# Parameter load split into three transfers, with start-up work on ScalarE, VectorE and TensorE reordered around it

A Trainium2 kernel in raw Bass, reviewed for correctness before it was run.

## The reference

~~~python
import numpy as np
import jax
import jax.numpy as jnp
def _softmax(x, axis=-1):
    return jax.nn.softmax(x, axis=axis)
def _gelu(x):
    return jax.nn.gelu(x, approximate=True)
def _silu(x):
    return jax.nn.silu(x)
def _sigmoid(x):
    return jax.nn.sigmoid(x)
def _layernorm(x, axis=-1, eps=1e-05):
    m = jnp.mean(x, axis=axis, keepdims=True)
    v = jnp.var(x, axis=axis, keepdims=True)
    return (x - m) / jnp.sqrt(v + eps)
def _scatter_add(tgt, idx, src, axis=0):
    return tgt.at[idx].add(src)
def _segment_sum(src, seg, n):
    return jax.ops.segment_sum(src, seg, n)
kernel_name = 'mk_conv_seq_d2_conv_nchw512_r4_376f6e'
def setup_inputs(seed: int=0):
    np.random.seed(seed)
    _w = jnp.asarray
    def _rec_inputs():
        import jax
        import jax.numpy as jnp
        _gk = jax.random.key(seed)
        x = -0.000125 + 0.9999 * jax.random.normal(jax.random.fold_in(_gk, 1), (16, 128, 16, 16), jnp.float32)
        return x
    x = _rec_inputs()
    def _L0_conv_setup():
        import jax, jax.numpy as jnp
        import numpy as np
        NUM_TOPK = 25
        key = jax.random.key(seed)
        ks = jax.random.split(key, 8)
        B, C, H, W = (16, 128, 16, 16)
        E, T = (64, 192)
        s = 0.02
        return {'feat': jax.random.normal(ks[0], (B, C, H, W), jnp.float32), 'text_emb': jax.random.normal(ks[1], (T,), jnp.float32), 'density_w': jax.random.normal(ks[2], (C,), jnp.float32) * s, 'density_b': jnp.zeros((), jnp.float32), 'sparse_w': jax.random.normal(ks[3], (E, C), jnp.float32) * s, 'sparse_b': jnp.zeros((E,), jnp.float32), 'text_w': jax.random.normal(ks[4], (E, T), jnp.float32) * s, 'text_b': jnp.zeros((E,), jnp.float32), 'out_w': jax.random.normal(ks[5], (C, E), jnp.float32) * s, 'out_b': jnp.zeros((C,), jnp.float32)}
    _L0_conv_all = _L0_conv_setup()
    _L0_conv_in = {k: v for k, v in _L0_conv_all.items() if k in ('text_emb', 'density_w', 'density_b', 'sparse_w', 'sparse_b', 'text_w', 'text_b', 'out_w', 'out_b')}
    del _L0_conv_all
    def _L1_conv_setup():
        import jax, jax.numpy as jnp
        import numpy as np
        B, C, H, W = (4, 128, 16, 16)
        CQK = C // 8
        key = jax.random.key(seed)
        ks = jax.random.split(key, 8)
        s = 0.05
        return {'x': jax.random.normal(ks[0], (B, C, H, W), dtype=jnp.float32), 'Wq': jax.random.normal(ks[1], (CQK, C), dtype=jnp.float32) * s, 'bq': jax.random.normal(ks[2], (CQK,), dtype=jnp.float32) * s, 'Wk': jax.random.normal(ks[3], (CQK, C), dtype=jnp.float32) * s, 'bk': jax.random.normal(ks[4], (CQK,), dtype=jnp.float32) * s, 'Wv': jax.random.normal(ks[5], (C, C), dtype=jnp.float32) * s, 'bv': jax.random.normal(ks[6], (C,), dtype=jnp.float32) * s, 'gamma': jax.random.normal(ks[7], (1,), dtype=jnp.float32)}
    _L1_conv_all = _L1_conv_setup()
    _L1_conv_in = {k: v for k, v in _L1_conv_all.items() if k in ('Wq', 'bq', 'Wk', 'bk', 'Wv', 'bv', 'gamma')}
    del _L1_conv_all
    return {'x': x, 'L0_conv_text_emb': _L0_conv_in['text_emb'], 'L0_conv_density_w': _L0_conv_in['density_w'], 'L0_conv_density_b': _L0_conv_in['density_b'], 'L0_conv_sparse_w': _L0_conv_in['sparse_w'], 'L0_conv_sparse_b': _L0_conv_in['sparse_b'], 'L0_conv_text_w': _L0_conv_in['text_w'], 'L0_conv_text_b': _L0_conv_in['text_b'], 'L0_conv_out_w': _L0_conv_in['out_w'], 'L0_conv_out_b': _L0_conv_in['out_b'], 'L1_conv_Wq': _L1_conv_in['Wq'], 'L1_conv_bq': _L1_conv_in['bq'], 'L1_conv_Wk': _L1_conv_in['Wk'], 'L1_conv_bk': _L1_conv_in['bk'], 'L1_conv_Wv': _L1_conv_in['Wv'], 'L1_conv_bv': _L1_conv_in['bv'], 'L1_conv_gamma': _L1_conv_in['gamma']}
def reference(x, L0_conv_text_emb, L0_conv_density_w, L0_conv_density_b, L0_conv_sparse_w, L0_conv_sparse_b, L0_conv_text_w, L0_conv_text_b, L0_conv_out_w, L0_conv_out_b, L1_conv_Wq, L1_conv_bq, L1_conv_Wk, L1_conv_bk, L1_conv_Wv, L1_conv_bv, L1_conv_gamma):
    import jax
    import jax.numpy as jnp
    def _L0_conv_ref(feat, text_emb, density_w, density_b, sparse_w, sparse_b, text_w, text_b, out_w, out_b):
        import jax, jax.numpy as jnp
        import numpy as np
        NUM_TOPK = 25
        B, C, H, W = feat.shape
        density = jax.nn.sigmoid(jnp.einsum('bchw,c->bhw', feat, density_w) + density_b).reshape(B, H * W)
        _, topk_idx = jax.lax.top_k(density, NUM_TOPK)
        feat_flat = feat.reshape(B, C, H * W).transpose(0, 2, 1)
        sparse_feat = jnp.take_along_axis(feat_flat, topk_idx[:, :, None], axis=1)
        text_feat = text_w @ text_emb + text_b
        fused = jnp.einsum('bkc,ec->bke', sparse_feat, sparse_w) + sparse_b + text_feat
        fused = jnp.einsum('bke,ce->bkc', fused, out_w) + out_b
        tensor_flat = feat_flat.at[jnp.arange(B)[:, None], topk_idx].set(fused)
        return tensor_flat.transpose(0, 2, 1).reshape(B, C, H, W)
    def _L1_conv_ref(x, Wq, bq, Wk, bk, Wv, bv, gamma):
        import jax, jax.numpy as jnp
        import numpy as np
        B, C, H, W = (4, 128, 16, 16)
        CQK = C // 8
        b, c, h, w = x.shape
        hw = h * w
        q = jnp.einsum('bchw,dc->bdhw', x, Wq) + bq[None, :, None, None]
        k = jnp.einsum('bchw,dc->bdhw', x, Wk) + bk[None, :, None, None]
        v = jnp.einsum('bchw,dc->bdhw', x, Wv) + bv[None, :, None, None]
        q = q.reshape(b, -1, hw)
        k = k.reshape(b, -1, hw)
        v = v.reshape(b, -1, hw)
        attn = jax.nn.softmax(jnp.einsum('bdi,bdj->bij', q, k), axis=-1)
        out = jnp.einsum('bcj,bij->bci', v, attn).reshape(b, c, h, w)
        return gamma[0] * out + x
    def _gn(v, G=32, eps=1e-05):
        B_, C_, H_, W_ = v.shape
        g = v.reshape(B_, G, C_ // G, H_, W_)
        m = jnp.mean(g, axis=(2, 3, 4), keepdims=True)
        s = jnp.var(g, axis=(2, 3, 4), keepdims=True)
        return ((g - m) / jnp.sqrt(s + eps)).reshape(v.shape)
    def _ln_c(v, eps=1e-06):
        m = jnp.mean(v, axis=1, keepdims=True)
        s = jnp.var(v, axis=1, keepdims=True)
        return (v - m) / jnp.sqrt(s + eps)
    def _ln_t(v, eps=1e-05):
        m = jnp.mean(v, axis=-1, keepdims=True)
        s = jnp.var(v, axis=-1, keepdims=True)
        return (v - m) / jnp.sqrt(s + eps)
    def _to_tokens(v):
        B_, C_, H_, W_ = v.shape
        return v.reshape(B_, C_, H_ * W_).transpose(0, 2, 1)
    def _from_tokens(t, like):
        B_, C_, H_, W_ = like.shape
        return t.transpose(0, 2, 1).reshape(B_, C_, H_, W_)
    x = _L0_conv_ref(x, L0_conv_text_emb, L0_conv_density_w, L0_conv_density_b, L0_conv_sparse_w, L0_conv_sparse_b, L0_conv_text_w, L0_conv_text_b, L0_conv_out_w, L0_conv_out_b)
    x = _L1_conv_ref(x, L1_conv_Wq, L1_conv_bq, L1_conv_Wk, L1_conv_bk, L1_conv_Wv, L1_conv_bv, L1_conv_gamma)
    return x
_drawn_inputs = setup_inputs
def setup_inputs(seed=0):
    import zlib
    import numpy as np
    out = dict(_drawn_inputs(seed))
    spreads = {'L0_conv_sparse_b': (0.0, 0.8),
     'L0_conv_text_b': (0.0, 0.8),
     'L0_conv_out_b': (0.0, 0.274)}
    factors = {'L0_conv_text_emb': 4.519,
     'L0_conv_sparse_w': 4.738,
     'L0_conv_text_w': 4.433,
     'L1_conv_Wq': 8.0,
     'L1_conv_bq': 8.0,
     'L1_conv_Wk': 8.0,
     'L1_conv_bk': 8.0,
     'L1_conv_Wv': 8.0,
     'L1_conv_bv': 8.0}
    for name, (base, spread) in spreads.items():
        noise = np.random.default_rng([zlib.crc32(name.encode()), seed]).standard_normal(out[name].shape)
        drawn = base * np.exp(spread * noise) if base else spread * noise
        out[name] = jnp.asarray(drawn.astype(out[name].dtype))
    for name, factor in factors.items():
        out[name] = (out[name] * factor).astype(out[name].dtype)
    return out
~~~

## The kernel before

This version passed the check below.

~~~python
from contextlib import ExitStack
import concourse.bass as bass
from concourse import mybir
from concourse.alu_op_type import AluOpType as ALU
ACT = mybir.ActivationFunctionType
AX = mybir.AxisListType
F32 = mybir.dt.float32
BF16 = mybir.dt.bfloat16
U32 = mybir.dt.uint32
TOPK = 25
SIGMOID_IS_ONE = 16.635532
SIGMOID_IS_ZERO = -88.72284
TAKEN = -3.0e38
PART_PAIRS = [(0, 1), (0, 2), (0, 0), (1, 0), (2, 0), (1, 1)]
def pairs_of(side, part):
    at = [c for c, pair in enumerate(PART_PAIRS) if pair[side] == part]
    step = at[1] - at[0] if len(at) > 1 else 1
    assert at == list(range(at[0], at[-1] + 1, step))
    return at[0], at[-1] + 1, step, len(at)
def parameter_columns(C, E, T, D):
    widths = [("density_w", 1), ("density_b", 1), ("gamma", 1), ("bv", 1), ("out_b", 1), ("bqk", 1),
              ("wvT", C), ("wqkT", 2 * D), ("outwT", C), ("sparse_w", C), ("sparse_b", 1), ("text_b", 1),
              ("text_wT", 2 * E), ("emb", 2)]
    at, columns = 0, {}
    for name, width in widths:
        columns[name] = slice(at, at + width)
        at += width
    return columns, at
def sparse_fusion_attention(nc, x, params, E, T, D, out):
    B, C, H, W = x.shape
    HW = H * W
    QUAD = 32
    GB = 128 // QUAD
    G = B // GB
    PB = 2
    NP = B // PB
    FP = GB // PB
    JC = HW // 128
    VC = C + 1
    NS = len(PART_PAIRS)
    KP = NS * D
    assert C == 128 and 2 * D == QUAD and B == G * GB and KP + QUAD == 128
    COLS, PAR_COLS = parameter_columns(C, E, T, D)
    PAR_EARLY = COLS["outwT"].start
    x_view = x.rearrange("b c h w -> c b (h w)")
    out_view = out.rearrange("b c h w -> c b (h w)")
    stack_dram = nc.dram_tensor("stack_dram", (G, 2, GB, D, NS, HW), BF16, kind="Internal").ap()
    stack_write = stack_dram.rearrange("g s j d c n -> g s (j d) c n")
    stack_read = stack_dram.rearrange("g s j d c n -> g (d c) (s j) n")
    with ExitStack() as ctx:
        def sb(name, shape, dt=F32):
            return ctx.enter_context(nc.sbuf_tensor(name, shape, dt))
        def sem(name):
            return ctx.enter_context(nc.semaphore(name))
        bank0 = ctx.enter_context(nc.psum_tensor("bank0", [128, 512], F32))
        s_bank = ctx.enter_context(nc.psum_tensor("s_bank", [128, PB, 512], F32))
        t_bank = ctx.enter_context(nc.psum_tensor("t_bank", [128, PB, 512], F32))
        o_bank = ctx.enter_context(nc.psum_tensor("o_bank", [128, PB, 512], F32))
        bank7 = ctx.enter_context(nc.psum_tensor("bank7", [128, 512], F32))
        bank = [bank0[:], s_bank[:, 0], s_bank[:, 1], t_bank[:, 0], t_bank[:, 1],
                o_bank[:, 0], o_bank[:, 1], bank7[:]]
        def block_of(name, rows):
            return par[0:rows, COLS[name]]
        tok = sb("tok", [128, B, HW])
        fused = sb("fused", [128, B, HW])
        par = sb("par", [128, PAR_COLS])
        density_w_col, density_b_col = block_of("density_w", C), block_of("density_b", 128)
        gamma_col, bv_col, out_b_col = block_of("gamma", C), block_of("bv", C), block_of("out_b", C)
        bqk_col = block_of("bqk", 128)
        wvT_raw, wqkT, outwT = block_of("wvT", C), block_of("wqkT", C), block_of("outwT", E)
        sparse_rows = block_of("sparse_w", E)
        sparse_b_col, text_b_col = block_of("sparse_b", E), block_of("text_b", E)
        text_wT, emb_cols = block_of("text_wT", T // 2), block_of("emb", T // 2)
        wvT = sb("wvT", [C, C])
        gbv = sb("gbv", [C, 1])
        fuseT = sb("fuseT", [C, C])
        e_text = sb("e_text", [E, 1])
        e_sum = sb("e_sum", [E, 1])
        c_col = sb("c_col", [C, 1])
        dens_w = sb("dens_w", [C, G, QUAD])
        ident = sb("ident", [128, 128])
        ident16 = sb("ident16", [128, 128], BF16)
        idle_input = sb("idle_input", [128, 512], BF16)
        key_a = sb("key_a", [128, 2, HW])
        key_b = sb("key_b", [128, 2, HW])
        top8 = sb("top8", [128, 8])
        last8 = sb("last8", [128, 8])
        mask = sb("mask", [128, 2, HW], BF16)
        sel = sb("sel", [128, B], BF16)
        rem1 = sb("rem1", [128, 2, HW])
        parts = sb("parts", [128, G, 3, HW], BF16)
        stack = sb("stack", [128, G, 2, GB, HW], BF16)
        val = sb("val", [128, B, JC, VC])
        neg_max = sb("neg_max", [128, 2, PB, JC, 128], BF16)
        ew = sb("ew", [128, 2, PB, JC, HW])
        rsum = sb("rsum", [128, 2, PB, JC])
        att = sb("att", [128, 2, PB, JC, C])
        LOGITS_BANK = [0, 7]
        MASK_BANK = [3, 4, 3, 4, 5, 6, 1, 2]
        PROJECT_BANK = [5, 3, 4, 5]
        VAL_BANK = [0, 7, 0, 7, 7, 6, 7, 7]
        VAL_BANK_FREE = [0, 0, 1, 2, 4, 0, 5, 7]
        IDLE_PRODUCTS = 8
        def queries(b):
            return stack[:, b // GB, 0, b % GB, :]
        def keys_of(b):
            return stack[:, b // GB, 1, b % GB, :]
        def transposed_bank(p):
            return s_bank if p == 1 else t_bank
        def sum_bank(p):
            return s_bank if p == NP - 1 else o_bank
        def back_bank(p, i):
            return bank[0] if p == NP - 1 and i == 1 else bank[7]
        x_in = [sem(f"x_in{i}") for i in range(NP)]
        par_in = [sem("par_in0"), sem("par_in1")]
        idle_ready = sem("idle_ready")
        dve_const = sem("dve_const")
        dens_w_ready = sem("dens_w_ready")
        ident_zero = sem("ident_zero")
        ident_ready = sem("ident_ready")
        ident16_ready = sem("ident16_ready")
        sel_zero = sem("sel_zero")
        sel_ready = sem("sel_ready")
        shift_const = sem("shift_const")
        const_ready = sem("const_ready")
        wvT_ready = sem("wvT_ready")
        fuse_done = sem("fuse_done")
        fuse_ready = sem("fuse_ready")
        text_done = sem("text_done")
        text_ready = sem("text_ready")
        e_text_ready = sem("e_text_ready")
        c_done = sem("c_done")
        c_ready = sem("c_ready")
        logits_done = sem("logits_done")
        keys_ready = sem("keys_ready")
        topk_step = sem("topk_step")
        mask_ready = sem("mask_ready")
        fused_done = sem("fused_done")
        fused_ready = sem("fused_ready")
        bcast_done = sem("bcast_done")
        tok_ready = sem("tok_ready")
        qk_done = sem("qk_done")
        p0_ready = sem("p0_ready")
        r1_ready = sem("r1_ready")
        p1_ready = sem("p1_ready")
        p2_ready = sem("p2_ready")
        parts_out = [sem(f"parts_out{g}") for g in range(G)]
        stack_in = [sem(f"stack_in{g}") for g in range(G)]
        val_done = sem("val_done")
        val_ready = sem("val_ready")
        s_done = sem("s_done")
        max_ready = sem("max_ready")
        row_done = sem("row_done")
        row_ready = sem("row_ready")
        st_done = sem("st_done")
        ew_ready = sem("ew_ready")
        att_done = sem("att_done")
        rsum_ready = sem("rsum_ready")
        att_ready = sem("att_ready")
        back_done = sem("back_done")
        res_ready = sem("res_ready")
        stored = sem("stored")
        block = ctx.enter_context(nc.Block())
        @block.sync
        def _(sp):
            for i in range(NP):
                if i == FP:
                    sp.dma_start(par[:, PAR_EARLY:], params[:, PAR_EARLY:]).then_inc(par_in[1], 16)
                sp.dma_start(tok[:, PB * i:PB * (i + 1), :],
                             x_view[:, PB * i:PB * (i + 1), :]).then_inc(x_in[i], 16)
            def parts_store(g):
                for t in range(3):
                    sp.wait_ge((p0_ready, p1_ready, p2_ready)[t], g + 1)
                    for side in range(2):
                        first, end, step, copies = pairs_of(side, t)
                        sp.dma_start(stack_write[g, side, :, first:end:step, :],
                                     parts[side::2, g, t, :].unsqueeze(1).to_broadcast([GB * D, copies, HW])
                                     ).then_inc(parts_out[g], 16)
            def stack_load(g):
                sp.wait_ge(parts_out[g], 16 * 6)
                sp.dma_start(stack[0:KP, g].rearrange("p s j n -> p (s j) n"), stack_read[g]
                             ).then_inc(stack_in[g], 16)
            for g in range(G):
                parts_store(g)
                stack_load(g)
            for p in range(NP - 1):
                sp.wait_ge(res_ready, p + 1)
                sp.dma_start(out_view[:, PB * p:PB * (p + 1), :],
                             tok[:, PB * p:PB * (p + 1), :]).then_inc(stored, 16)
            for i in range(PB):
                b = PB * (NP - 1) + i
                sp.wait_ge(res_ready, NP + i)
                sp.dma_start(out_view[:, b, :], tok[:, b, :]).then_inc(stored, 16)
            sp.wait_ge(stored, 16 * (NP - 1 + PB))
        @block.gpsimd
        def _(pool):
            pool.memset(sel[:], 0.0).then_inc(sel_zero, 1)
            pool.wait_ge(sel_zero, 1)
            sel_view = sel[:].rearrange("p (g j) -> p g j", j=GB)
            pool.affine_select(out=sel_view, in_=sel_view, compare_op=ALU.not_equal, fill=1.0, base=0,
                               pattern=[[-1, G], [-QUAD, GB]], channel_multiplier=1).then_inc(sel_ready, 1)
            pool.memset(ident[:], 0.0).then_inc(ident_zero, 1)
            pool.wait_ge(ident_zero, 1)
            pool.affine_select(out=ident[:], in_=ident[:], compare_op=ALU.not_equal, fill=1.0, base=0,
                               pattern=[[-1, 128]], channel_multiplier=1).then_inc(ident_ready, 1)
            pool.memset(val[:, :, :, C:VC], 1.0).then_inc(const_ready, 1)
            pool.wait_ge(ident_ready, 1)
            pool.tensor_copy(ident16[:], ident[:]).then_inc(ident16_ready, 1)
            for g in range(G):
                pool.wait_ge(p1_ready, g + 1)
                pool.tensor_tensor(parts[:, g, 2, :], rem1[:, g % 2, :], parts[:, g, 1, :], ALU.subtract
                                   ).then_inc(p2_ready, 1)
        @block.scalar
        def _(act):
            act.dma_start(par[:, 0:PAR_EARLY], params[:, 0:PAR_EARLY]).then_inc(par_in[0], 16)
            act.wait_ge(idle_ready, 1)
            for g in range(G):
                last = act.activation(stack[KP:128, g, 1].rearrange("p j n -> p (j n)").rearrange(
                    "p (k n) -> p k n", k=2), idle_input[KP:128].unsqueeze(1).to_broadcast([128 - KP, 2, 512]),
                    ACT.Exp)
            last.then_inc(shift_const, 1)
            act.wait_ge(fuse_done, 1)
            act.copy(fuseT[:], bank[6][:, 0:C]).then_inc(fuse_ready, 1)
            act.wait_ge(text_done, 1)
            act.activation(e_text[:], bank[5][0:E, 0:1], ACT.Identity, bias=text_b_col).then_inc(e_text_ready, 1)
            act.wait_ge(e_text_ready, 1)
            act.activation(e_sum[:], e_text[:], ACT.Identity, bias=sparse_b_col).then_inc(text_ready, 1)
            act.wait_ge(c_done, 1)
            act.activation(c_col[:], bank[5][:, 0:1], ACT.Identity, bias=out_b_col).then_inc(c_ready, 1)
            act.wait_ge(c_ready, 1)
            def fused_out(i):
                act.wait_ge(fused_done, i + 1)
                act.activation(fused[:, PB * i:PB * (i + 1), :],
                               bank[1 + i % 2].rearrange("p (b n) -> p b n", b=PB),
                               ACT.Identity, bias=c_col[:]).then_inc(fused_ready, 1)
            def first_part(g):
                act.wait_ge(qk_done, g + 1)
                act.activation(parts[:, g, 0, :], bank[PROJECT_BANK[g]][:, 0:HW], ACT.Identity, bias=bqk_col
                               ).then_inc(p0_ready, 1)
            def second_part(g):
                act.wait_ge(r1_ready, g + 1)
                act.copy(parts[:, g, 1, :], rem1[:, g % 2, :]).then_inc(p1_ready, 1)
            def val_out(i):
                if i == 0:
                    act.wait_ge(const_ready, 1)
                act.wait_ge(val_done, i + 1)
                act.copy(val[:, PB * i:PB * (i + 1), :, 0:C],
                         bank[VAL_BANK[i]].rearrange("p (b j n) -> p b j n", b=PB, j=JC)
                         ).then_inc(val_ready, 1)
            def row_out(p):
                act.wait_ge(row_done, p + 1)
                first = PB * p % GB
                act.copy(stack[KP:128, PB * p // GB, 0, first:first + PB, :],
                         bank[0][KP:128].rearrange("p (i n) -> p i n", i=PB)).then_inc(row_ready, 1)
            def exp_step(p, i):
                act.wait_ge(st_done, PB * p + i + 1)
                if p >= 2:
                    act.wait_ge(att_done, PB * (p - 2) + i + 1)
                act.activation(ew[:, p % 2, i], transposed_bank(p)[:, i].rearrange("p (j n) -> p j n", j=JC), ACT.Exp
                               ).then_inc(ew_ready, 1)
            for i in range(3):
                fused_out(i)
            first_part(0)
            second_part(0)
            for i in range(3, NP):
                fused_out(i)
            val_out(0)
            first_part(1)
            val_out(1)
            second_part(1)
            first_part(2)
            val_out(2)
            second_part(2)
            first_part(3)
            val_out(3)
            row_out(0)
            second_part(3)
            val_out(4)
            exp_step(0, 0)
            row_out(1)
            exp_step(0, 1)
            val_out(5)
            exp_step(1, 0)
            exp_step(1, 1)
            val_out(6)
            row_out(2)
            val_out(7)
            for p in range(2, NP):
                exp_step(p, 0)
                exp_step(p, 1)
                if p + 1 < NP:
                    row_out(p + 1)
        @block.vector
        def _(dve):
            steps = [0]
            def chain(ins):
                steps[0] += 1
                ins.then_inc(topk_step, 1)
                dve.wait_ge(topk_step, steps[0])
            dve.memset(idle_input[:], 0.0).then_inc(idle_ready, 1)
            dve.memset(last8[:], TAKEN)
            dve.memset(dens_w[:], 0.0).then_inc(dve_const, 1)
            dve.wait_ge(dve_const, 1)
            dve.wait_ge(par_in[0], 16)
            for g in range(G):
                last = dve.tensor_copy(dens_w[:, g, g:g + 1], density_w_col)
            last.then_inc(dens_w_ready, 1)
            dve.tensor_scalar(wvT[:], wvT_raw, gamma_col, None, ALU.mult)
            dve.tensor_tensor(gbv[:], bv_col, gamma_col, ALU.mult).then_inc(wvT_ready, 1)
            dve.memset(neg_max[:], 0.0).then_inc(shift_const, 1)
            def token_step(i):
                pair = slice(PB * i, PB * (i + 1))
                dve.wait_ge(fused_ready, i + 1)
                dve.wait_ge(bcast_done, i + 1)
                dve.copy_predicated(tok[:, pair, :],
                                    bank[MASK_BANK[i]].rearrange("p (b n) -> p b n", b=PB).bitcast(U32),
                                    fused[:, pair, :]).then_inc(tok_ready, 1)
            def remainder(g):
                dve.wait_ge(p0_ready, g + 1)
                if g >= 2:
                    dve.wait_ge(p2_ready, g - 1)
                dve.scalar_tensor_tensor(out=rem1[:, g % 2, :], in0=bank[PROJECT_BANK[g]][:, 0:HW],
                                         scalar=bqk_col, in1=parts[:, g, 0, :],
                                         op0=ALU.add, op1=ALU.subtract).then_inc(r1_ready, 1)
            def keys_out(h):
                dve.wait_ge(logits_done, h + 1)
                dve.tensor_scalar(key_b[:, h], bank[LOGITS_BANK[h]][:, 0:HW], density_b_col,
                                  SIGMOID_IS_ONE, ALU.add, ALU.min).then_inc(keys_ready, 1)
            def keys_from_below(h):
                dve.wait_ge(keys_ready, h + 1)
                chain(dve.tensor_scalar(key_a[:, h], key_b[:, h], SIGMOID_IS_ZERO, None, ALU.max))
            def top_k_round(h, r):
                keys, free = (key_a, key_b) if r % 2 == 0 else (key_b, key_a)
                chain(dve.max(top8[:], keys[:, h]))
                chain(dve.match_replace(out=free[:, h], in_to_replace=top8[:], in_values=keys[:, h],
                                        imm_value=TAKEN))
            def top_k_last(h):
                chain(dve.max(top8[:], key_b[:, h]))
                chain(dve.tensor_copy(last8[:, 0:TOPK % 8], top8[:, 0:TOPK % 8]))
                chain(dve.match_replace(out=key_a[:, h], in_to_replace=last8[:], in_values=key_b[:, h],
                                        imm_value=TAKEN))
                dve.tensor_scalar(mask[:, h], key_a[:, h], TAKEN, None, ALU.is_equal
                                  ).then_inc(mask_ready, 1)
            def max_step(p):
                dve.wait_ge(s_done, p + 1)
                if p >= 2:
                    dve.wait_ge(row_done, p - 1)
                dve.tensor_reduce(neg_max[:, p % 2, :, :, KP],
                                  s_bank[:].rearrange("p i (c n) -> p i c n", c=JC),
                                  axis=AX.X, op=ALU.max, negate=True).then_inc(max_ready, 1)
            assert TOPK // 8 == 3
            keys_out(0)
            keys_from_below(0)
            for r in range(3):
                top_k_round(0, r)
            top_k_last(0)
            for i in range(FP):
                token_step(i)
            keys_out(1)
            keys_from_below(1)
            top_k_round(1, 0)
            remainder(0)
            top_k_round(1, 1)
            top_k_round(1, 2)
            top_k_last(1)
            for i in range(FP, NP - 1):
                token_step(i)
            remainder(1)
            token_step(NP - 1)
            remainder(2)
            dve.wait_ge(shift_const, 2)
            max_step(0)
            remainder(3)
            max_step(1)
            def norm_step(p, images, n):
                o_all = sum_bank(p)[:].rearrange("p i (c n) -> p i c n", c=JC)
                dve.wait_ge(att_done, PB * p + images.stop)
                if p >= 2:
                    dve.wait_ge(back_done, p - 1)
                dve.reciprocal(rsum[:, p % 2, images, :], o_all[:, images, :, C]).then_inc(rsum_ready, 1)
                dve.wait_ge(rsum_ready, n)
                k = images.stop - images.start
                dve.tensor_tensor(att[:, p % 2, images], o_all[:, images, :, 0:C],
                                  rsum[:, p % 2, images, :].unsqueeze(3).to_broadcast([128, k, JC, C]),
                                  ALU.mult).then_inc(att_ready, 1)
            def result_step(p, images, n):
                at_bank = back_bank(p, images.start)
                dve.wait_ge(back_done, n)
                at = tok[:, PB * p + images.start:PB * p + images.stop, :]
                dve.scalar_tensor_tensor(out=at,
                                         in0=at_bank.rearrange("p (b n) -> p b n", b=PB)[:, images, :],
                                         scalar=gbv[:], in1=at,
                                         op0=ALU.add, op1=ALU.add).then_inc(res_ready, 1)
            both = slice(0, PB)
            dve.wait_ge(wvT_ready, 1)
            for p in range(NP - 1):
                norm_step(p, both, p + 1)
                if p < 2:
                    max_step(p + 2)
                if p == 1:
                    result_step(0, both, 1)
                    max_step(4)
                if p >= 2:
                    if p + 3 < NP:
                        max_step(p + 3)
                    result_step(p - 1, both, p)
            for i in range(PB):
                norm_step(NP - 1, slice(i, i + 1), NP + i)
                if i == 0:
                    result_step(NP - 2, both, NP - 1)
            for i in range(PB):
                result_step(NP - 1, slice(i, i + 1), NP + i)
        @block.tensor
        def _(pe):
            def density(g):
                for j in range(GB):
                    if j % PB == 0:
                        pe.wait_ge(x_in[(GB * g + j) // PB], 16)
                    last = pe.matmul(bank[LOGITS_BANK[min(g, 1)]][QUAD * j:QUAD * (j + 1), 0:HW],
                                     dens_w[:, g, :], tok[:, GB * g + j, :],
                                     start=g < 2, stop=g in (0, G - 1))
                    if g == 0 and j == PB - 1:
                        idle(2)
                if g in (0, G - 1):
                    last.then_inc(logits_done, 1)
            def fuse(i):
                if i >= 2:
                    pe.wait_ge(fused_ready, i - 1)
                pe.matmul(bank[1 + i % 2], fuseT[:],
                          tok[:, PB * i:PB * (i + 1), :].rearrange("p b n -> p (b n)"),
                          start=True, stop=True).then_inc(fused_done, 1)
            def idle(n):
                for _ in range(n):
                    pe.matmul(bank[3], idle_input[:, 0:128], idle_input[:], start=True, stop=True)
            pe.wait_ge(idle_ready, 1)
            idle(IDLE_PRODUCTS)
            pe.wait_ge(dens_w_ready, 1)
            density(0)
            idle(2)
            pe.wait_ge(par_in[1], 16)
            pe.matmul(bank[6][:, 0:C], sparse_rows, outwT, start=True, stop=True).then_inc(fuse_done, 1)
            for t in range(2):
                last = pe.matmul(bank[5][0:E, 0:1], text_wT[:, E * t:E * (t + 1)], emb_cols[:, t:t + 1],
                                 start=t == 0, stop=t == 1)
            last.then_inc(text_done, 1)
            pe.wait_ge(fuse_ready, 1)
            fuse(0)
            pe.wait_ge(text_ready, 1)
            pe.matmul(bank[5][:, 0:1], outwT, e_sum[:], start=True, stop=True).then_inc(c_done, 1)
            density(1)
            fuse(1)
            density(2)
            def broadcast(i):
                if i == 4:
                    pe.wait_ge(r1_ready, 1)
                if i >= 6:
                    pe.wait_ge(fused_ready, i + 1)
                for b in range(PB * i, PB * (i + 1)):
                    last = pe.matmul(bank[MASK_BANK[i]][:, HW * (b % PB):HW * (b % PB + 1)],
                                     sel[:, b:b + 1].to_broadcast([128, 128]), mask[:, min(b // GB, 1)], start=True, stop=True)
                last.then_inc(bcast_done, 1)
            def project(g):
                if g == 0:
                    pe.wait_ge(c_ready, 1)
                pe.wait_ge(tok_ready, FP * (g + 1))
                for j in range(GB):
                    last = pe.matmul(bank[PROJECT_BANK[g]][QUAD * j:QUAD * (j + 1), 0:HW], wqkT,
                                     tok[:, GB * g + j, :], start=True, stop=True)
                last.then_inc(qk_done, 1)
            def values(i):
                if i == 0:
                    pe.wait_ge(keys_ready, 1)
                    pe.wait_ge(wvT_ready, 1)
                if i == 1:
                    pe.wait_ge(keys_ready, 2)
                if VAL_BANK_FREE[i] > 0:
                    pe.wait_ge(val_ready, VAL_BANK_FREE[i])
                pe.wait_ge(tok_ready, i + 1)
                for c in range(PB * JC):
                    last = pe.matmul(bank[VAL_BANK[i]][:, 128 * c:128 * (c + 1)],
                                     tok[:, PB * i + c // JC, 128 * (c % JC):128 * (c % JC + 1)],
                                     wvT[:], start=True, stop=True)
                last.then_inc(val_done, 1)
            def scores(p):
                pe.wait_ge(stack_in[PB * p // GB], 16)
                if p == 0:
                    pe.wait_ge(tok_ready, NP)
                if p == 2:
                    pe.wait_ge(ew_ready, PB * 2)
                if p > 0:
                    pe.wait_ge(max_ready, p)
                for i in range(PB):
                    for c in range(JC):
                        last = pe.matmul(s_bank[:, i, HW * c:HW * (c + 1)],
                                         queries(PB * p + i)[0:KP, 128 * c:128 * (c + 1)],
                                         keys_of(PB * p + i)[0:KP], start=True, stop=True)
                last.then_inc(s_done, 1)
            def shift_rows(p):
                pe.wait_ge(max_ready, p + 1)
                if p == 0:
                    pe.wait_ge(ident16_ready, 1)
                    pe.wait_ge(shift_const, 2)
                    pe.wait_ge(val_ready, 3)
                if p > 0:
                    pe.wait_ge(row_ready, p)
                for i in range(PB):
                    for c in range(JC):
                        at = HW * i + 128 * c
                        last = pe.matmul(bank[0][:, at:at + 128], neg_max[:, p % 2, i, c, :], ident16[:],
                                         start=True, stop=True)
                last.then_inc(row_done, 1)
            def scores_transposed(p):
                pe.wait_ge(row_ready, p + 1)
                if p == 0:
                    pe.wait_ge(r1_ready, 3)
                if p == 1:
                    pe.wait_ge(max_ready, 2)
                if p > 1:
                    pe.wait_ge(ew_ready, PB * p if p > 2 else PB)
                for i in range(PB):
                    for c in range(JC):
                        last = pe.matmul(transposed_bank(p)[:, i, HW * c:HW * (c + 1)],
                                         keys_of(PB * p + i)[:, 128 * c:128 * (c + 1)],
                                         queries(PB * p + i), start=True, stop=True)
                    last.then_inc(st_done, 1)
            def attend(p, i):
                pe.wait_ge(ew_ready, PB * p + i + 1)
                if p == 0 and i == 0:
                    pe.wait_ge(r1_ready, G)
                if p == 0 and i == 1:
                    pe.wait_ge(val_ready, 6)
                if 0 < p < NP - 1:
                    pe.wait_ge(att_ready, p)
                for c in range(JC):
                    for j in range(JC):
                        last = pe.matmul(sum_bank(p)[:, i, HW * c:HW * c + VC],
                                         ew[:, p % 2, i, j, 128 * c:128 * (c + 1)],
                                         val[:, PB * p + i, j, :],
                                         start=j == 0, stop=j == JC - 1)
                last.then_inc(att_done, 1)
            def back(p, images):
                if p == 0:
                    pe.wait_ge(val_ready, NP)
                if p > 0:
                    pe.wait_ge(res_ready, p)
                for i in images:
                    at = back_bank(p, i)
                    for c in range(JC):
                        last = pe.transpose(at[:, HW * i + 128 * c:HW * i + 128 * (c + 1)],
                                            att[:, p % 2, i, c, :], ident[:])
                last.then_inc(back_done, 1)
            pe.wait_ge(sel_ready, 1)
            pe.wait_ge(mask_ready, 1)
            for i in range(FP):
                broadcast(i)
            density(3)
            fuse(2)
            project(0)
            for i in range(3, NP):
                fuse(i)
            pe.wait_ge(mask_ready, 2)
            for i in range(FP, 6):
                broadcast(i)
            values(0)
            for i in range(6, NP):
                broadcast(i)
            project(1)
            values(1)
            project(2)
            values(2)
            project(3)
            scores(0)
            values(3)
            scores(1)
            shift_rows(0)
            values(4)
            scores_transposed(0)
            shift_rows(1)
            values(5)
            scores_transposed(1)
            attend(0, 0)
            attend(0, 1)
            scores(2)
            values(6)
            attend(1, 0)
            shift_rows(2)
            scores(3)
            attend(1, 1)
            scores_transposed(2)
            values(7)
            shift_rows(3)
            pe.wait_ge(att_ready, 1)
            back(0, range(PB))
            for p in range(2, NP):
                if p + 2 < NP:
                    scores(p + 2)
                if 2 < p < NP - 1:
                    scores_transposed(p + 1)
                attend(p, 0)
                if p == 2:
                    scores_transposed(p + 1)
                if p + 2 < NP:
                    shift_rows(p + 2)
                if p < NP - 1:
                    attend(p, 1)
                pe.wait_ge(att_ready, p)
                back(p - 1, range(PB))
            attend(NP - 1, 1)
            for i in range(PB):
                pe.wait_ge(att_ready, NP + i)
                back(NP - 1, range(i, i + 1))
_OUTS = [((16, 128, 16, 16), 'float32')]
def kernel(x, L0_conv_text_emb, L0_conv_density_w, L0_conv_density_b, L0_conv_sparse_w, L0_conv_sparse_b,
           L0_conv_text_w, L0_conv_text_b, L0_conv_out_w, L0_conv_out_b, L1_conv_Wq, L1_conv_bq, L1_conv_Wk,
           L1_conv_bk, L1_conv_Wv, L1_conv_bv, L1_conv_gamma):
    import numpy as _np
    import concourse.bacc as _bacc
    from concourse import mybir as _mybir
    from concourse.bass_utils import run_bass_kernel_spmd as _run
    C, E, T, D = x.shape[1], L0_conv_sparse_w.shape[0], L0_conv_text_w.shape[1], L1_conv_Wq.shape[0]
    columns, width = parameter_columns(C, E, T, D)
    params = _np.zeros((128, width), _np.float32)
    a = _np.asarray
    params[:, columns["density_w"]] = a(L0_conv_density_w)[:, None]
    params[:, columns["density_b"]] = a(L0_conv_density_b)
    params[:, columns["gamma"]] = a(L1_conv_gamma)[0]
    params[:, columns["bv"]] = a(L1_conv_bv)[:, None]
    params[:, columns["out_b"]] = a(L0_conv_out_b)[:, None]
    for row in range(0, 128, 2 * D):
        params[row:row + 2 * D:2, columns["bqk"]] = a(L1_conv_bq)[:, None]
        params[row + 1:row + 2 * D:2, columns["bqk"]] = a(L1_conv_bk)[:, None]
    params[:, columns["wvT"]] = a(L1_conv_Wv).T
    first = columns["wqkT"].start
    params[:, first:first + 2 * D:2] = a(L1_conv_Wq).T
    params[:, first + 1:first + 2 * D:2] = a(L1_conv_Wk).T
    params[0:E, columns["outwT"]] = a(L0_conv_out_w).T
    params[0:E, columns["sparse_w"]] = a(L0_conv_sparse_w)
    params[0:E, columns["sparse_b"]] = a(L0_conv_sparse_b)[:, None]
    params[0:E, columns["text_b"]] = a(L0_conv_text_b)[:, None]
    for t in range(2):
        first = columns["text_wT"].start + E * t
        params[0:T // 2, first:first + E] = a(L0_conv_text_w)[:, T // 2 * t:T // 2 * (t + 1)].T
        params[0:T // 2, columns["emb"].start + t] = a(L0_conv_text_emb)[T // 2 * t:T // 2 * (t + 1)]
    nc = _bacc.Bacc("TRN2", target_bir_lowering=False, num_devices=1)
    arrays = {"in_x_dram": _np.ascontiguousarray(x), "in_params_dram": params}
    ins = [nc.dram_tensor(name, v.shape, _mybir.dt.from_np(v.dtype), kind="ExternalInput").ap()
           for name, v in arrays.items()]
    outs = [nc.dram_tensor(f"out_{i}_dram", shape, _mybir.dt.from_np(_np.dtype(dtype)), kind="ExternalOutput").ap()
            for i, (shape, dtype) in enumerate(_OUTS)]
    sparse_fusion_attention(nc, *ins, E, T, D, *outs)
    r = _run(nc, [arrays], core_ids=[0])
    got = tuple(r.results[0][f"out_{i}_dram"] for i in range(len(_OUTS)))
    return got[0]
~~~

## The change

The change shortens the kernel's start. The parameter block now arrives as a tiny column slice, a fusion slice limited to the rows in use, and a value/query-key weight slice queued behind more of the image loads. Scaling the value weights moves into the second top-k pass, half of the constant-one key rows are written after the first fused tiles, and three fuse products are issued earlier. Semaphores are renamed and split so that each consumer waits for exactly the slice or constant it needs.

~~~diff
--- before.py
+++ after.py
@@ -40,9 +40,12 @@
     NS = len(PART_PAIRS)
     KP = NS * D
     assert C == 128 and 2 * D == QUAD and B == G * GB and KP + QUAD == 128
     COLS, PAR_COLS = parameter_columns(C, E, T, D)
-    PAR_EARLY = COLS["outwT"].start
+    COLUMNS = slice(0, COLS["wvT"].start)
+    WEIGHTS = slice(COLS["wvT"].start, COLS["outwT"].start)
+    FUSION = slice(COLS["outwT"].start, PAR_COLS)
+    FUSION_ROWS = max(E, T // 2)
     x_view = x.rearrange("b c h w -> c b (h w)")
     out_view = out.rearrange("b c h w -> c b (h w)")
     stack_dram = nc.dram_tensor("stack_dram", (G, 2, GB, D, NS, HW), BF16, kind="Internal").ap()
     stack_write = stack_dram.rearrange("g s j d c n -> g s (j d) c n")
@@ -111,9 +114,11 @@
             return s_bank if p == NP - 1 else o_bank
         def back_bank(p, i):
             return bank[0] if p == NP - 1 and i == 1 else bank[7]
         x_in = [sem(f"x_in{i}") for i in range(NP)]
-        par_in = [sem("par_in0"), sem("par_in1")]
+        columns_in = sem("columns_in")
+        fusion_in = sem("fusion_in")
+        weights_in = sem("weights_in")
         idle_ready = sem("idle_ready")
         dve_const = sem("dve_const")
         dens_w_ready = sem("dens_w_ready")
         ident_zero = sem("ident_zero")
@@ -121,8 +126,9 @@
         ident16_ready = sem("ident16_ready")
         sel_zero = sem("sel_zero")
         sel_ready = sem("sel_ready")
         shift_const = sem("shift_const")
+        neg_max_zero = sem("neg_max_zero")
         const_ready = sem("const_ready")
         wvT_ready = sem("wvT_ready")
         fuse_done = sem("fuse_done")
         fuse_ready = sem("fuse_ready")
@@ -164,9 +170,12 @@
         @block.sync
         def _(sp):
             for i in range(NP):
                 if i == FP:
-                    sp.dma_start(par[:, PAR_EARLY:], params[:, PAR_EARLY:]).then_inc(par_in[1], 16)
+                    sp.dma_start(par[0:FUSION_ROWS, FUSION], params[0:FUSION_ROWS, FUSION]
+                                 ).then_inc(fusion_in, 16)
+                if i == 2 * FP:
+                    sp.dma_start(par[:, WEIGHTS], params[:, WEIGHTS]).then_inc(weights_in, 16)
                 sp.dma_start(tok[:, PB * i:PB * (i + 1), :],
                              x_view[:, PB * i:PB * (i + 1), :]).then_inc(x_in[i], 16)
             def parts_store(g):
                 for t in range(3):
@@ -211,18 +220,21 @@
                 pool.tensor_tensor(parts[:, g, 2, :], rem1[:, g % 2, :], parts[:, g, 1, :], ALU.subtract
                                    ).then_inc(p2_ready, 1)
         @block.scalar
         def _(act):
-            act.dma_start(par[:, 0:PAR_EARLY], params[:, 0:PAR_EARLY]).then_inc(par_in[0], 16)
+            act.dma_start(par[:, COLUMNS], params[:, COLUMNS]).then_inc(columns_in, 16)
+            def ones(g):
+                act.activation(stack[KP:128, g, 1].rearrange("p (h j) n -> p h (j n)", h=2),
+                               idle_input[KP:128].unsqueeze(1).to_broadcast([128 - KP, 2, 512]), ACT.Exp
+                               ).then_inc(shift_const, 1)
             act.wait_ge(idle_ready, 1)
-            for g in range(G):
-                last = act.activation(stack[KP:128, g, 1].rearrange("p j n -> p (j n)").rearrange(
-                    "p (k n) -> p k n", k=2), idle_input[KP:128].unsqueeze(1).to_broadcast([128 - KP, 2, 512]),
-                    ACT.Exp)
-            last.then_inc(shift_const, 1)
+            ones(0)
+            ones(1)
             act.wait_ge(fuse_done, 1)
             act.copy(fuseT[:], bank[6][:, 0:C]).then_inc(fuse_ready, 1)
             act.wait_ge(text_done, 1)
+            act.wait_ge(columns_in, 16)
+            act.wait_ge(fusion_in, 16)
             act.activation(e_text[:], bank[5][0:E, 0:1], ACT.Identity, bias=text_b_col).then_inc(e_text_ready, 1)
             act.wait_ge(e_text_ready, 1)
             act.activation(e_sum[:], e_text[:], ACT.Identity, bias=sparse_b_col).then_inc(text_ready, 1)
             act.wait_ge(c_done, 1)
@@ -259,8 +271,10 @@
                 act.activation(ew[:, p % 2, i], transposed_bank(p)[:, i].rearrange("p (j n) -> p j n", j=JC), ACT.Exp
                                ).then_inc(ew_ready, 1)
             for i in range(3):
                 fused_out(i)
+            ones(2)
+            ones(3)
             first_part(0)
             second_part(0)
             for i in range(3, NP):
                 fused_out(i)
@@ -300,15 +314,13 @@
             dve.memset(idle_input[:], 0.0).then_inc(idle_ready, 1)
             dve.memset(last8[:], TAKEN)
             dve.memset(dens_w[:], 0.0).then_inc(dve_const, 1)
             dve.wait_ge(dve_const, 1)
-            dve.wait_ge(par_in[0], 16)
+            dve.wait_ge(columns_in, 16)
             for g in range(G):
                 last = dve.tensor_copy(dens_w[:, g, g:g + 1], density_w_col)
             last.then_inc(dens_w_ready, 1)
-            dve.tensor_scalar(wvT[:], wvT_raw, gamma_col, None, ALU.mult)
-            dve.tensor_tensor(gbv[:], bv_col, gamma_col, ALU.mult).then_inc(wvT_ready, 1)
-            dve.memset(neg_max[:], 0.0).then_inc(shift_const, 1)
+            dve.memset(neg_max[:], 0.0).then_inc(neg_max_zero, 1)
             def token_step(i):
                 pair = slice(PB * i, PB * (i + 1))
                 dve.wait_ge(fused_ready, i + 1)
                 dve.wait_ge(bcast_done, i + 1)
@@ -347,8 +359,12 @@
                     dve.wait_ge(row_done, p - 1)
                 dve.tensor_reduce(neg_max[:, p % 2, :, :, KP],
                                   s_bank[:].rearrange("p i (c n) -> p i c n", c=JC),
                                   axis=AX.X, op=ALU.max, negate=True).then_inc(max_ready, 1)
+            def value_weights():
+                dve.wait_ge(weights_in, 16)
+                dve.tensor_scalar(wvT[:], wvT_raw, gamma_col, None, ALU.mult)
+                dve.tensor_tensor(gbv[:], bv_col, gamma_col, ALU.mult).then_inc(wvT_ready, 1)
             assert TOPK // 8 == 3
             keys_out(0)
             keys_from_below(0)
             for r in range(3):
@@ -356,8 +372,9 @@
             top_k_last(0)
             for i in range(FP):
                 token_step(i)
             keys_out(1)
+            value_weights()
             keys_from_below(1)
             top_k_round(1, 0)
             remainder(0)
             top_k_round(1, 1)
@@ -367,9 +384,9 @@
                 token_step(i)
             remainder(1)
             token_step(NP - 1)
             remainder(2)
-            dve.wait_ge(shift_const, 2)
+            dve.wait_ge(neg_max_zero, 1)
             max_step(0)
             remainder(3)
             max_step(1)
             def norm_step(p, images, n):
@@ -418,10 +435,8 @@
                         pe.wait_ge(x_in[(GB * g + j) // PB], 16)
                     last = pe.matmul(bank[LOGITS_BANK[min(g, 1)]][QUAD * j:QUAD * (j + 1), 0:HW],
                                      dens_w[:, g, :], tok[:, GB * g + j, :],
                                      start=g < 2, stop=g in (0, G - 1))
-                    if g == 0 and j == PB - 1:
-                        idle(2)
                 if g in (0, G - 1):
                     last.then_inc(logits_done, 1)
             def fuse(i):
                 if i >= 2:
@@ -436,20 +451,22 @@
             idle(IDLE_PRODUCTS)
             pe.wait_ge(dens_w_ready, 1)
             density(0)
             idle(2)
-            pe.wait_ge(par_in[1], 16)
+            pe.wait_ge(fusion_in, 16)
             pe.matmul(bank[6][:, 0:C], sparse_rows, outwT, start=True, stop=True).then_inc(fuse_done, 1)
             for t in range(2):
                 last = pe.matmul(bank[5][0:E, 0:1], text_wT[:, E * t:E * (t + 1)], emb_cols[:, t:t + 1],
                                  start=t == 0, stop=t == 1)
             last.then_inc(text_done, 1)
+            idle(2)
             pe.wait_ge(fuse_ready, 1)
             fuse(0)
             pe.wait_ge(text_ready, 1)
             pe.matmul(bank[5][:, 0:1], outwT, e_sum[:], start=True, stop=True).then_inc(c_done, 1)
+            fuse(1)
             density(1)
-            fuse(1)
+            fuse(2)
             density(2)
             def broadcast(i):
                 if i == 4:
                     pe.wait_ge(r1_ready, 1)
@@ -461,8 +478,9 @@
                 last.then_inc(bcast_done, 1)
             def project(g):
                 if g == 0:
                     pe.wait_ge(c_ready, 1)
+                    pe.wait_ge(weights_in, 16)
                 pe.wait_ge(tok_ready, FP * (g + 1))
                 for j in range(GB):
                     last = pe.matmul(bank[PROJECT_BANK[g]][QUAD * j:QUAD * (j + 1), 0:HW], wqkT,
                                      tok[:, GB * g + j, :], start=True, stop=True)
@@ -498,9 +516,9 @@
             def shift_rows(p):
                 pe.wait_ge(max_ready, p + 1)
                 if p == 0:
                     pe.wait_ge(ident16_ready, 1)
-                    pe.wait_ge(shift_const, 2)
+                    pe.wait_ge(shift_const, G)
                     pe.wait_ge(val_ready, 3)
                 if p > 0:
                     pe.wait_ge(row_ready, p)
                 for i in range(PB):
@@ -553,11 +571,11 @@
             pe.wait_ge(mask_ready, 1)
             for i in range(FP):
                 broadcast(i)
             density(3)
-            fuse(2)
+            fuse(3)
             project(0)
-            for i in range(3, NP):
+            for i in range(4, NP):
                 fuse(i)
             pe.wait_ge(mask_ready, 2)
             for i in range(FP, 6):
                 broadcast(i)
~~~

## The check

The check is the build for the chip, then a run in the instruction-level simulator with its race detector on. The run must end, and the outputs must be finite and agree with the reference within bounds. The ways it can end:

A. it passes
B. a data race: two accesses to the same memory (SBUF, PSUM or DRAM) that nothing orders, a PSUM bank conflict among them
C. a semaphore race: a wait that different increments can meet, or an increment or clear that is not ordered with a wait and can change what the wait sees
D. deadlock or hang: instructions wait on each other for ever, whether the build finds the cycle, the simulator stops, or the run times out
E. NaN or inf turns up in an output or on the way
F. wrong values: finite, but they differ from the reference by more than the check allows
G. a read of memory that was never written or still holds another tile's data, or an access out of bounds
H. the build refuses the kernel: no space, an operand or instruction that the hardware rules do not allow, or a check of the builder such as low-precision accumulation
I. the chip stops the program with an error

## The review, before the run

**Parameter slices (most changed, checked first).** The column offsets are 0–5 single columns, `wvT` 6–133, `wqkT` 134–165, `outwT` 166–293, `sparse_w` 294–421, the two biases 422–423, `text_wT` 424–551 and `emb` 552–553. `COLUMNS`, `WEIGHTS` and `FUSION` are therefore 0:6, 6:166 and 166:554, which are disjoint and complete.

`FUSION_ROWS` is max(64, 96) = 96. Every block in that slice is read through `block_of(..., E)` or `block_of(..., T // 2)`, so the unwritten rows 96–127 are never read.

Readers of each slice:
- COLUMNS: VectorE waits `columns_in` before its first use. ScalarE now waits `columns_in` before `e_text`, ahead of `out_b_col` and `bqk_col`.
- FUSION: TensorE has `pe.wait_ge(fusion_in, 16)` before `sparse_rows`. ScalarE has its own wait before `text_b_col`.
- WEIGHTS: `value_weights` waits `weights_in` before `wvT_raw`. `project(0)` waits it before `wqkT`, and later projects follow in TensorE order.

The sync queue issues all three image/parameter phases with no wait between them, so no parameter wait can close a cycle.

**wvT and gbv.** Both are now written after `keys_out(1)`. TensorE's `values(0)` waits `wvT_ready`, and VectorE waits it before the first `result_step`. The increment sits on the later of two in-order VectorE instructions, as before. `keys_out(1)` needs `density(3)`, which precedes `values(0)` on TensorE, so there is no deadlock.

**shift_const.** It now has four increments, all from ScalarE, and one wait at `G` = 4 in `shift_rows(0)`. No intermediate count is waited on. The rows `stack[KP:128, g, 1]` are read only by `scores_transposed`, which follows `shift_rows(0)`. `scores` reads `[0:KP]` only. `stack_load` writes partitions 0–95, so it does not touch the late `ones(2)` and `ones(3)`.

**neg_max.** The memset increments `neg_max_zero`, and VectorE waits it before `max_step(0)`. TensorE reads after `max_ready`, so the memset is ordered for it transitively. The old code already relied on transitive order, for example ScalarE reading `text_b_col` through TensorE's wait.

**Fuse order.** The sequence is 0, 1, 2, then 3 after `density(3)`, then `range(4, NP)`. Each runs once and in increasing order, which `fused_done` counts require.
- Data: `fuse(1)` needs `x_in[1]`, waited in `density(0)`. `fuse(2)` needs `x_in[2]`, and `fuse(3)` needs `x_in[3]`, both waited in `density(1)`.
- Banks: `fuse(2)` rewrites bank 1 after `fused_ready` ≥ 1. `fuse(3)` rewrites bank 2 after ≥ 2. `fuse(4)` waits for 3, which `fused_out(2)` supplies before `first_part(0)`.
- Progress: `fuse(2)` depends on `c_col`, whose product is issued before `fuse(1)`. `fuse(5)` still waits for `fused_out(3)`, behind `second_part(0)` and `remainder(0)`. Those need only `project(0)` and `density(3)`, both already issued.

**Accumulation.** `density(1..3)` accumulates in bank 7. The products interleaved between them write banks 1, 3 and 4, so no `start` clears bank 7's bits.

**Idle products.** The extra `idle(2)` writes bank 3, which nobody reads before `broadcast(0)` overwrites it. Removing the idle inside `density(0)` has no data effect.

**tok overwrites.** `token_step(i)` still waits `fused_ready` i+1 and `bcast_done` i+1. These come after `fuse(i)` and after the density products on those images.

**Shapes and numerics.** The `ones` view `"p (h j) n -> p h (j n)"` is [32, 2, 512] with unit inner step, matching the broadcast input. No arithmetic changed.

**Least trusted place.** The one-step split-and-merge `rearrange` in `ones` deserves the least trust, because the old code used two steps. Its strides are regular (512 and 1), so it should be accepted.

Chances: A 93%, B 2%, C 1%, D 1%, E 0.5%, F 0.5%, G 1%, H 1%, I 0%.

Forecast: A

## The result

The version passed the check. It also gave the right result on a Trainium2 chip.

## Why

The before version passed and this version passed. No run with a part left out is shown, so each "would have broken" below is read from the code and not run.

**Weights slice.** This is a place where a new wait was added. `par[:, WEIGHTS]` is issued on the sync queue at `i == 2 * FP`, and it has two readers.

VectorE reads `wvT_raw` after `dve.wait_ge(weights_in, 16)`. TensorE reads `wqkT` in `project(0)` after `pe.wait_ge(weights_in, 16)`.

TensorE's other waits are not on that transfer's own semaphore. `tok_ready` at 2 comes from `token_step(1)`, which stands before `value_weights()` on VectorE. `x_in[6]` and `x_in[7]` in `density(3)` belong to other transfers. The Trainium skill's DMA page says completion is not first in, first out per issuing engine. Without the new line, no wait on that transfer's own semaphore would stand ahead of the read of `wqkT`. Later projects follow on the same engine.

**Fusion rows.** `FUSION_ROWS` is max(64, 96) = 96. The text products read 96 rows and the other fusion blocks read 64. With only `E` rows loaded, rows 64–95 of `text_wT` and `emb` would be unwritten, which the simulator fills with NaN.

**Order of fuse products.** TensorE issues 0, 1, 2, 3, then `range(4, NP)`, each once. Input data is covered: `fuse(1)` follows `density(0)`, which waits `x_in[1]`. `fuse(2)` and `fuse(3)` follow `density(1)`, which waits `x_in[2]` and `x_in[3]`.

Bank reuse is covered by `pe.wait_ge(fused_ready, i - 1)`. Had the loop stayed at `range(3, NP)`, a second `fuse(3)` would have raised `fused_done` to 5 early. Then `fused_out(4)` could have read bank 1 before `fuse(4)` finished.

**No cycle from the earlier fuse(2).** It waits for `fused_ready` at 1. That comes from `fused_out(0)`, which stands after `act.wait_ge(c_ready, 1)`. The product that increments `c_done` stands before `fuse(1)` on TensorE, so it is already issued. Had `fuse(2)` stood before that product, TensorE would have waited on ScalarE, and ScalarE on a product still behind `fuse(2)`.

The later wait also closes. `fuse(5)` needs `fused_out(3)`, behind `second_part(0)`, which needs `remainder(0)`. That needs `project(0)` and `density(3)`, both ahead of `fuse(5)`.

**Constant-one rows.** `ones` increments `shift_const` four times, all on ScalarE, and `shift_rows(0)` waits for `G` = 4. The rows `stack[KP:128, g, 1]` are read first in `scores_transposed(0)`, which follows it. `idle_input` is never rewritten, so the later `ones(2)` and `ones(3)` read the same zeros and Exp gives one. `stack_load` writes rows 0–95 only.

A wait left at 2 might still have been ordered in practice. `scores(0)` depends on `first_part(0)`, which follows `ones(3)` on ScalarE.

**Value weights.** `values(0)` waits `wvT_ready`. It also stands after `pe.wait_ge(mask_ready, 2)`, which VectorE raises only after `value_weights()`. VectorE waits `wvT_ready` again before it reads `gbv`.

**Open accumulation.** `density(1)` to `density(3)` accumulate in bank 7. `fuse(2)`, `broadcast(0)` and `broadcast(1)` now fall between them and write banks 1, 3 and 4. None clears bank 7.

**Not settled.** Two waits appear redundant: ScalarE's `columns_in` and `fusion_in` also follow through TensorE's semaphores, and the before version passed without them. No speed figure is shown, so nothing says whether the start became faster.

## On a chip

A simulator run shows one timing of the three parameter transfers against the image loads; on a chip their landing order may differ, since the skill's DMA page says completion is not first in, first out per issuing engine. The code answers this with one semaphore per slice, and the chip run shown gave the right result. How many chip runs that covers is not shown.

## The review in hindsight

The forecast of A was right. The deciding steps were the slice arithmetic ("0:6, 6:166 and 166:554, which are disjoint and complete"), the row bound of 96, and the walk through the fuse order with its banks and `fused_ready` counts.

One sentence can be misread: "The sync queue issues all three image/parameter phases with no wait between them". Of the three parameter slices, COLUMNS is issued by ScalarE with `act.dma_start`. The conclusion stands, because that transfer is ScalarE's first instruction and waits for nothing.

On WEIGHTS the review named the wait in `project(0)` without saying that `tok_ready` at 2 does not lead back to that transfer's semaphore: it is raised before `value_weights()`.

For `wvT` it closed the deadlock question through `density(3)`. A shorter route was there: `values(0)` stands behind `mask_ready` at 2, which VectorE raises after `value_weights()`.

## What to carry to other kernels

When one load is split into several, list every reader of each piece on every engine, and find the wait that covers it. Do not rely on a wait on another transfer from the same queue: the skill's DMA page says completion is not first in, first out per issuing engine and names the transfer's own completion semaphore as the ordering to use. When instructions of a counted sequence move, recount that each runs once and in order, and that whatever frees its bank stands ahead of it. When a load is narrowed in rows, take the largest row count that any block in it is read with.
